# A change to a kernel

A Trainium2 kernel in raw Bass for eight cores. Each change is traced through the code before it is run; then its result is given, and at the end why.

## The inputs

The reference program's inputs, by name, type and shape, before any split over the cores:

~~~text
L0_attn_x: float32 [2, 2048, 512]
L0_attn_wq: float32 [2048, 512]
L0_attn_wk: float32 [512, 512]
L0_attn_wv: float32 [512, 512]
L0_attn_wo: float32 [512, 2048]
L0_ffn_w_up_q: int32 [2048, 512]
L0_ffn_w_up_scale: float32 [2048, 8]
L0_ffn_b_up: float32 [2048]
L0_ffn_w_up_lora_a: float32 [512, 16]
L0_ffn_w_up_lora_b: float32 [16, 2048]
L0_ffn_w_down_q: int32 [512, 2048]
L0_ffn_w_down_scale: float32 [512, 32]
L0_ffn_b_down: float32 [512]
L0_ffn_w_down_lora_a: float32 [2048, 16]
L0_ffn_w_down_lora_b: float32 [16, 512]
~~~

## The kernel

This version passes the check below. Parts that the changes do not touch are left out, as marked.

~~~python
from contextlib import ExitStack
import numpy as np
import concourse.bass as bass
from concourse import mybir
F32 = mybir.dt.float32
F32R = mybir.dt.float32r
I32 = mybir.dt.int32
ALU = mybir.AluOpType
ACT = mybir.ActivationFunctionType
NCORES = 8
P = 128
BATCH, SEQ, D = 2, 2048, 512
QUARTERS = NCORES // BATCH
OWN = SEQ // QUARTERS
PRE = SEQ - OWN
CHUNKS, OWN_CHUNKS = SEQ // P, OWN // P
PRE_CHUNKS = CHUNKS - OWN_CHUNKS
H, HKV, DH = 16, 4, 128
GROUP = H // HKV
KT = D // P
HALF = DH // 2
HID, RANK, QBLOCK = 2048, 16, 64
HT = HID // P
LN_EPS = 1e-5
# ... lines 25 to 33 stand in the diff
AHEAD = 6
Q_RING, O_RING = 4, 8
PIECES = [("k", kt) for kt in range(KT)] + [("v", kt) for kt in range(KT)] + [("q", hh) for hh in range(Q_RING)]
PROLOGUE_PIECES = [("q", 4), ("q", 5), ("o", 0), ("q", 6), ("o", 1), ("q", 7)]
# ... lines 38 to 44 left out
FFN_FIRST = len(PIECES)
# ... lines 46 to 50 left out
FFN_PIECES = []
for _side, _m in STEPS:
    if _side == "down":
        FFN_PIECES.append(("down", _m))
    elif _m % 2 == 0:
        FFN_PIECES += [("up", _m), ("up", _m + 1)]
PIECES += FFN_PIECES
PIECE = {name: p for p, name in enumerate(PIECES)}
RING = O_RING + Q_RING
def slot_of(p):
    kind, i = PIECES[p]
    if p >= FFN_FIRST:
        return FFN_SLOTS[(p - FFN_FIRST) % RING]
    if kind == "q":
        return i - Q_RING if i in (Q_RING, Q_RING + 1) else O_RING + i % Q_RING
    return {"k": i, "v": KT + i, "o": (i + 2) % O_RING}[kind]
FFN_SLOTS = [*range(O_RING, RING), *range(2, O_RING), 0, 1]
SLOT = [slot_of(p) for p in range(len(PIECES))]
# ... lines 69 to 74 stand in the diff
LORA_COLS = 2 * (D + HID)
LORA_ORDER = (0, 5, 9, 1, 6, 2, 7, 3, 8, 4)
LORA_LOADS = {4: (0, 1), 6: (2,), 7: (3,), 9: (4,), 10: (5,), 11: (6,), 13: (7,), 14: (8,)}
LORA_SPLITS = {5: (0,), 6: (1,), 8: (2,), 9: (3,), 10: (4,), 11: (5,), 13: (6,)}
LORA_LATE = {2: 7, 6: 8, 12: 9}
LORA_FIRST = 2 * W
POOL_TILES = 6
FIRST_UPS = 4
# ... lines 83 to 88 stand in the diff
H_RING = 4
TR_USES = [("x", 0)]
for _n in range(CHUNKS):
    TR_USES += [("x", _n + 1)] if _n + 1 < CHUNKS else []
    TR_USES += [("k", _n)] if _n >= PRE_CHUNKS else []
TR_USE = {name: u for u, name in enumerate(TR_USES)}
def rates():
    return np.exp2(np.float32(-8.0) * np.arange(1, H + 1, dtype=np.float32) / np.float32(H)).astype(np.float64)
def angles():
    inv = np.float32(1.0) / np.power(np.float32(10000.0), np.arange(0, DH, 2, dtype=np.float32) / np.float32(DH))
    return (np.arange(SEQ, dtype=np.float32)[:, None] * inv[None, :].astype(np.float32)).astype(np.float64)
def decay_tables():
    lam, r = rates(), np.arange(P, dtype=np.float64)
    far = PRE - 1 - np.arange(PRE, dtype=np.float64).reshape(PRE_CHUNKS, P)
# ... lines 103 to 110 left out
def first_live_heads():
    table = decay_tables()["c_k_decay"].reshape(P, CHUNKS - 1, HKV, GROUP)
    live = (table != 0.0).any(axis=0)
    assert not (live[:, :, :-1] & ~live[:, :, 1:]).any()
    return [[int(GROUP - live[n, g].sum()) for g in range(HKV)] for n in range(CHUNKS - 1)]
# ... lines 116 to 126 left out
    return sum(counts[kind](i) for kind, i in LN_STEPS[:LN_STEPS.index(step)])
# ... lines 128 to 139 left out
def program(nc, ctx, dram):
# ... lines 141 to 156 left out
    _, xt_own_r = area("xt_own", 2 * KT * OWN)
# ... lines 158 to 173 left out
    def w_full(p):
        return part(w_ring, (SLOT[p] * 2 + 1) * W, W)
# ... lines 176 to 195 left out
    ROTATED = 6144
# ... lines 197 to 199 left out
    vd = [split_tile(arena, arena_r, ROTATED + 5120 + u * 4 * W, 2 * W) for u in range(2)]
# ... lines 201 to 207 left out
    stage = [part(arena, i * W, W) for i in range(STAGES)]
# ... lines 209 to 222 left out
    w_loaded = [sem(f"w_loaded{i}") for i in range(RING)]
# ... lines 224 to 226 left out
    x_loaded = [sem(f"x_loaded{i}") for i in range(X_GROUPS)]
    ident_loaded, decays_loaded = sem("ident_loaded"), sem("decays_loaded")
    tok_tables_loaded = [sem(f"tok_tables_loaded{i}") for i in range(2)]
# ... lines 230 to 233 left out
    stage_loaded = [sem(f"stage_loaded{i}") for i in range(STAGES)]
    ln_chain, var_ready, std_ready, ln_ready = sem("ln_chain"), sem("var_ready"), sem("std_ready"), sem("ln_ready")
# ... lines 236 to 243 left out
    vd_ready, vd_hi_ready, vd_lo_ready = sem("vd_ready"), sem("vd_hi_ready"), sem("vd_lo_ready")
    sum_ready, sum_copied, sum_decayed = sem("sum_ready"), sem("sum_copied"), sem("sum_decayed")
# ... lines 246 to 255 left out
    stage_read_pool, stage_read = sem("stage_read_pool"), sem("stage_read")
# ... lines 257 to 262 left out
    def loads_until(p):
        return sum(16 if o < FFN_FIRST else 32 for o in range(p + 1) if SLOT[o] == SLOT[p])
    def multiplied(p):
        kind, i = PIECES[p]
        return {"k": (kproj_ready, CHUNKS), "v": (vproj_ready, CHUNKS), "q": (qproj_ready, i + 1),
# ... lines 268 to 274 stand in the diff
        else:
            eng.wait_ge(w_hi_ready, p + 1 - sum(o < p for o in HIGH_ON_DVE))
    def low_count(p, on_dve):
        return sum((o in LOW_ON_DVE) == on_dve for o in range(p + 1))
    def stage_used(eng, u):
        if u < POOL_TILES:
            eng.wait_ge(stage_read_pool, u + 1)
        else:
            eng.wait_ge(stage_read, u - POOL_TILES + 1)
    def lora_cols(col, count):
        first = LORA_ORDER.index(col // W) * W + col % W
        return slice(first, first + count)
    def lora_place(k):
        return lora[:, k * W:(k + 1) * W]
    def lora_needed(i):
        side, m = FFN_PIECES[i]
# ... lines 291 to 295 left out
        return max(LORA_ORDER.index(lhs // W), LORA_ORDER.index(rhs // W)) + 1
    def lora_rows(s):
        return slice(2 * RANK, STACK) if s * W < LORA_RHS["up"] else slice(0, RANK)
    def state_formed(eng, g, c):
        eng.wait_ge(sum_copied, c * HKV + HALF_ORDER.index(g) + 1)
# ... lines 301 to 304 left out
    def ln_group_of(n):
        return next(i for i, g in enumerate(LN_GROUPS) if n in g)
    def on_dve(i):
        return sum(j not in LN_ON_POOL for j in range(i + 1))
    def raw_x(n):
        return x_ring[n // 4 % 2][:, n % 4, :] if n < PRE_CHUNKS else x_own[:, n % OWN_CHUNKS, :]
    def normal_x(n):
        return x_ring[n // 4 % 2][:, n % 4, :] if n < CHUNKS else x1n[:, n % OWN_CHUNKS, :]
    def xt(n):
        if n < PRE_CHUNKS:
# ... lines 315 to 317 left out
    first_live = first_live_heads()
    starts_at = [next(n for n in range(CHUNKS - 1) if first_live[n][g] < GROUP) for g in range(HKV)]
    def live_col(n):
        if n >= PRE_CHUNKS:
            return 0
        return DH * next(g for g in range(HKV) if first_live[n][g] < GROUP)
    LATE_COLS = live_col(0)
    LATE_CHUNK = next(n for n in range(CHUNKS) if live_col(n) < LATE_COLS)
    def early(p):
        return slice(LATE_COLS if p < 2 * KT else 0, W)
# ... lines 328 to 335 stand in the diff
        assert starts_at[0] >= 3
        return bank_st[0] if n == 1 else bank_k
    def output_parts(c):
        return ((0, W),) if c < OWN_CHUNKS - 1 else ((0, W // 2), (W // 2, W))
    OUTPUTS = [(c, c0, c1) for c in range(OWN_CHUNKS) for c0, c1 in output_parts(c)]
    block = ctx.enter_context(nc.Block())
    @block.sync
    def _(sp):
        def load_piece(p):
            in_slot = [o for o in range(p) if SLOT[o] == SLOT[p]]
            if in_slot:
                sp.wait_ge(*multiplied(in_slot[-1]))
            if p < FFN_FIRST:
                cols = early(p)
                sp.dma_start(w_full(p)[:, cols], dram["w_attn"][p * P:(p + 1) * P, cols]).then_inc(w_loaded[SLOT[p]], 16)
            else:
                i = p - FFN_FIRST
                load_stage(i, dram["w_ffn"][i * P:(i + 1) * P, :], I32)
                for e in range(P // QBLOCK):
                    scales = dram["w_scale"][e:e + 1, i * W:(i + 1) * W].partition_broadcast(QBLOCK)
                    sp.dma_start(w_full(p)[e * QBLOCK:(e + 1) * QBLOCK, :], scales).then_inc(w_loaded[SLOT[p]], 16)
        def load_stage(u, source, dtype):
            if u >= STAGES:
                stage_used(sp, u - STAGES)
            elif u >= 2:
                sp.wait_ge(qd_ready, H if u == STAGES - 1 else H - GROUP)
            sp.dma_start(stage[u % STAGES][0:source.shape[0]].bitcast(dtype), source).then_inc(stage_loaded[u % STAGES], 16)
# ... lines 363 to 373 left out
        def load_q_decay(g):
            if g >= 2:
                sp.wait_ge(qd_ready, (g - 1) * GROUP)
            sp.dma_start(q_decay[g % 2].rearrange("p h i -> p (h i)"), dram["c_q_decay"][:, g * W:(g + 1) * W])\
              .then_inc(q_decay_loaded[g % 2], 16)
        def load_x(i):
            first, count = LN_GROUPS[i][0], len(LN_GROUPS[i])
            if 8 <= first < PRE_CHUNKS:
                sp.wait_ge(tr_ready, TR_USE["x", first - 7] + 1)
            rows = dram["x"][first * P:(first + count) * P, :].rearrange("(c p) d -> p c d", p=P)
            c = first % OWN_CHUNKS
# ... lines 385 to 391 stand in the diff
                  .then_inc(tok_tables_loaded[i], 16)
        load_x(0)
        sp.dma_start(ident, dram["c_ident"]).then_inc(ident_loaded, 16)
        for p in range(KT):
            load_piece(p)
# ... lines 397 to 404 stand in the diff
        load_x(3)
        load_tok_tables(1)
# ... lines 407 to 418 stand in the diff
        sp.dma_start(sin, dram["c_sin"]).then_inc(q_tables_loaded, 16)
        sp.wait_ge(tr_ready, TR_USE["x", CHUNKS - 1] + 1)
        for g in range(2):
# ... lines 422 to 425 left out
        for t in range(TASKS):
# ... lines 427 to 437 left out
            if t == 10:
                sp.wait_ge(q_scaled, H)
                sp.wait_ge(q_rotated, H)
                for i in range(STAGES):
                    load_piece(FFN_FIRST + i)
            if t == 13:
                for i in range(STAGES, FFN_AHEAD):
                    load_piece(FFN_FIRST + i)
        for i in range(FFN_AHEAD, len(FFN_PIECES)):
# ... lines 447 to 452 left out
        for i, (c, c0, c1) in enumerate(OUTPUTS):
            sp.wait_ge(out_ready, i + 1)
            sp.dma_start(dram["out"][c * P:(c + 1) * P, c0:c1], out_sb[c][:, c0:c1]).then_inc(out_stored, 16)
        sp.wait_ge(out_stored, 16 * len(OUTPUTS))
    @block.tensor
    def _(pe):
# ... lines 459 to 466 left out
        def transpose_k(n):
# ... lines 468 to 470 left out
            for g in range(HKV):
                mm = pe.transpose(bank_tr[u % 2][:, g * P:(g + 1) * P], k_tok[n % 2][2][:, g * DH:(g + 1) * DH], ident)
            mm.then_inc(tr_ready, 1)
        def project_by_token(out, n, first, kts=range(KT)):
            hi, lo = xt(n)
            c0 = live_col(n)
            for kt in kts:
# ... lines 478 to 481 left out
                mm = split_product(pe, out[:, c0:W], (hi[:, kt, :], lo[:, kt, :]), weight(first + kt, c0, W),
                                   kt == 0, kt == KT - 1)
# ... lines 484 to 489 left out
        def values(n):
            if 1 <= n <= PRE_CHUNKS:
                pe.wait_ge(v_copied, n)
# ... lines 493 to 510 stand in the diff
        def query(hh):
            p = PIECE["q", hh]
            weights_ready(pe, p)
# ... lines 514 to 521 left out
            for kt in range(KT):
                mm = split_product(pe, bank_q[hh][:, :], weight(p, kt * DH, (kt + 1) * DH),
                                   (xt_own_hi[:, kt, :], xt_own_lo[:, kt, :]), kt == 0, kt == KT - 1)
            mm.then_inc(qproj_ready, 1)
        def scores(t):
# ... lines 527 to 531 left out
            pe.wait_ge(q_lo_ready, (g + 1) * GROUP)
            cols = slice(c * P, (c + 1) * P)
            lhs = (kt_own_hi[:, g, cols], kt_own_lo[:, g, cols])
            s = q_slot(g * GROUP)
            q_hi, q_lo = (q_tile_r[:, s:s + GROUP, j, cols] for j in (0, 1))
            out = bank_sc[:, :].rearrange("p (h i) -> p h i", h=GROUP)
            split_product(pe, out, lhs, (q_hi, q_lo), True, True).then_inc(sc_ready, 1)
        def from_state(t):
            g, c = divmod(t, OWN_CHUNKS)
            pe.wait_ge(qd_ready, (g + 1) * GROUP)
# ... lines 542 to 548 left out
        def from_chunk(t):
# ... lines 550 to 557 left out
            pr_hi, pr_lo, _ = pr_tile[t % 2]
# ... lines 559 to 607 left out
        def up(m, first=0, last=OWN_CHUNKS):
# ... lines 609 to 618 left out
            cols = slice(first * P, last * P)
# ... lines 620 to 625 left out
        def down(m):
# ... lines 627 to 631 left out
            for c in range(OWN_CHUNKS):
                if m == 0 and c >= 2:
                    pe.wait_ge(h_ready, c + 1)
                h = tuple(a[:, c * P:(c + 1) * P] for a in h_tile[m % H_RING][:2])
# ... lines 636 to 641 left out
        def warm_up_clock(count):
            for _ in range(count):
# ... lines 644 to 649 left out
        project_by_token(bank_v, 0, KT, range(KT // 2))
        transpose_x(1)
        project_by_token(bank_v, 0, KT, range(KT // 2, KT)).then_inc(vproj_ready, 1)
# ... lines 653 to 663 stand in the diff
            if n + 1 < CHUNKS:
# ... lines 665 to 673 stand in the diff
            query(hh)
        scores(0)
        for t in range(TASKS):
# ... lines 677 to 692 left out
        o_project(TASKS - 1, 0, GROUP // 2)
        transpose_x1(1)
        lora_product(4)
        o_project(TASKS - 1, GROUP // 2, GROUP)
# ... lines 697 to 711 left out
    def _(dve):
        def statistics(i):
            group = LN_GROUPS[i]
            base = ln_chain_before(("statistics", i))
            if group[0] < CHUNKS:
                dve.wait_ge(x_loaded[i], 16)
            else:
                dve.wait_ge(y_added, group[-1] - CHUNKS + 1)
            for n in group:
                dve.bn_stats(ln_stats[:, n, :], raw_x(n)).then_inc(ln_chain, 1)
            dve.wait_ge(ln_chain, base + len(group))
            for n in group:
                dve.bn_aggr(ln_mv[:, n, :], ln_stats[:, n, :]).then_inc(ln_chain, 1)
            if i in LN_ON_POOL:
                return
            dve.wait_ge(ln_chain, base + 2 * len(group))
            cols = slice(group[0], group[-1] + 1)
            dve.tensor_scalar(ln_ve[:, cols], ln_mv[:, cols, 1], LN_EPS, None, ALU.add).then_inc(var_ready, 1)
        def norm_scale(i):
            group = LN_GROUPS[i]
            base = ln_chain_before(("scale", i))
            cols, count = slice(group[0], group[-1] + 1), len(group)
            dve.wait_ge(std_ready, on_dve(i))
            dve.wait_ge(var_ready, on_dve(i))
            dve.reciprocal(ln_r0[:, cols], ln_std[:, cols]).then_inc(ln_chain, 1)
            dve.wait_ge(ln_chain, base + 1)
            for n in group:
                r0 = ln_r0[:, n:n + 1]
                dve.tensor_scalar(ln_t1[:, n:n + 1], ln_ve[:, n:n + 1], r0, r0, ALU.mult, ALU.mult).then_inc(ln_chain, 1)
            dve.wait_ge(ln_chain, base + 1 + count)
            dve.tensor_scalar(ln_t0[:, cols], ln_t1[:, cols], -0.5, 1.5, ALU.mult, ALU.add).then_inc(ln_chain, 1)
            dve.wait_ge(ln_chain, base + 2 + count)
            for n in group:
                dve.tensor_scalar(ln_rstd[:, n:n + 1], ln_t0[:, n:n + 1], ln_r0[:, n:n + 1], None, ALU.mult)\
                   .then_inc(ln_chain, 1)
            dve.wait_ge(ln_chain, base + 2 + 2 * count)
            for n in group:
                ins = dve.tensor_scalar(ln_nmr[:, n:n + 1], ln_mv[:, n, 0:1], ln_rstd[:, n:n + 1], -1.0,
                                        ALU.mult, ALU.mult)
            ins.then_inc(ln_ready, 1)
        def high_weight(p):
            dve.wait_ge(w_loaded[SLOT[p]], loads_until(p))
            cols = early(p)
            dve.tensor_copy(w_hi(p)[:, cols], w_full(p)[:, cols]).then_inc(w_hi_dve, 1)
        def low_weight(p):
            high_part_made(dve, p)
            lo, full, hi = (t[:, early(p)] for t in (w_lo(p), w_full(p), w_hi(p)))
            dve.tensor_tensor(lo, full, hi.bitcast(F32), ALU.subtract).then_inc(w_lo_dve, 1)
        def low_of_transposed(name):
# ... lines 761 to 763 left out
            if kind == "x":
                hi, lo = xt(n)
            else:
                cols = slice(n % OWN_CHUNKS * P, (n % OWN_CHUNKS + 1) * P)
# ... lines 768 to 778 stand in the diff
                return ap[:, c0:W].rearrange("p (h a i) -> p h a i", h=heads, a=2)
            def table(t, *lead):
                ap = t[:, n, :]
                for _ in lead:
                    ap = ap.unsqueeze(1)
                return ap.to_broadcast([P, *lead, HALF])
            src, dst, other = halves(key_bank(n)[:, :]), halves(k_tok[n % 2][2]), halves(rot_b(n))
            dve.tensor_tensor(dst, src, table(cos_tok, heads, 2), ALU.mult)
            dve.scalar_tensor_tensor(other[:, :, 0, :], src[:, :, 1, :], -1.0, table(sin_tok, heads), ALU.mult, ALU.mult)
            dve.tensor_tensor(other[:, :, 1, :], src[:, :, 0, :], table(sin_tok, heads), ALU.mult).then_inc(k_rotated, 1)
        def low_keys(n):
            dve.wait_ge(k_hi_ready, n + 1)
            if n >= PRE_CHUNKS:
# ... lines 792 to 800 stand in the diff
            dve.wait_ge(v_hi_ready, OWN_CHUNKS)
            dve.tensor_tensor(v_own_lo[:, c, :], bank_v[:, :], v_own_hi[:, c, :].bitcast(F32), ALU.subtract)\
               .then_inc(v_lo_dve, 1)
        def decay_sums(c, u):
            if c == 0 and u == 0:
                dve.wait_ge(decays_loaded, 32)
            for g in HALVES[u]:
                dve.wait_ge(sum_copied, c * HKV + HALF_ORDER.index(g) + 1)
                s = bank_st[g][:, :].rearrange("p (h e) -> p h e", e=DH)
                dec = block_decay[:, g * GROUP:(g + 1) * GROUP].unsqueeze(2).to_broadcast([P, GROUP, DH])
                dve.tensor_tensor(s, s, dec, ALU.mult).then_inc(sum_decayed, 1)
        def scale_query(hh):
# ... lines 813 to 817 left out
            dve.tensor_tensor(q, q, cos, ALU.mult).then_inc(q_scaled, 1)
# ... lines 819 to 823 left out
        def low_query(hh):
            dve.wait_ge(q_hi_ready, hh + 1)
            hi, lo = q_tile_r[:, q_slot(hh), 0, :], q_tile_r[:, q_slot(hh), 1, :]
            dve.tensor_tensor(lo, bank_q[hh][:, :], hi.bitcast(F32), ALU.subtract).then_inc(q_lo_ready, 1)
        def decay_query(hh):
            g, h = divmod(hh, GROUP)
# ... lines 830 to 836 left out
            dve.tensor_tensor(qd, q, dec, ALU.mult).then_inc(qd_ready, 1)
        def mask_scores(t):
# ... lines 839 to 842 left out
            dve.tensor_tensor(bank_sc[:, :], bank_sc[:, :], mask[g % 2], ALU.mult).then_inc(masked, 1)
        def low_scores(t):
            dve.wait_ge(pr_hi_ready, t + 1)
            hi, lo, _ = pr_tile[t % 2]
            dve.tensor_tensor(lo, bank_sc[:, :], hi.bitcast(F32), ALU.subtract).then_inc(pr_lo_ready, 1)
        def low_output(t):
            dve.wait_ge(o_hi_ready, t + 1)
            hi, lo, _ = o_tile[t % 2]
            dve.tensor_tensor(lo, bank_ob[:, :], hi.bitcast(F32), ALU.subtract).then_inc(o_lo_ready, 1)
# ... lines 852 to 864 stand in the diff
        def low_x1(c):
            dve.wait_ge(x1t_hi_ready, c + 1)
            cols = slice(c * P, (c + 1) * P)
            dve.tensor_tensor(xt_own_lo[:, :, cols], by_kt(bank_tr[c % 2][:, :]), xt_own_hi[:, :, cols].bitcast(F32),
                              ALU.subtract).then_inc(x1t_lo_ready, 1)
        def high_hidden(m):
            dve.wait_ge(h_ready, m + 1)
            hi, _, full = h_tile[m % H_RING]
            dve.tensor_copy(hi, full).then_inc(h_hi_ready, 1)
        dve.memset(warm_up[:, 0:1], 1.0).then_inc(warm, 1)
        dve.memset(minus_center, -CENTER).then_inc(warm, 1)
# ... lines 876 to 879 left out
        statistics(0)
        norm_scale(0)
        low_weight(0)
# ... lines 883 to 918 stand in the diff
            if n + 4 < CHUNKS:
                if n % 2 == 0:
# ... lines 921 to 926 stand in the diff
            rotate_keys(n)
            decay_sums(n - PRE_CHUNKS - 1, 1)
            low_decayed(n - 1, 1)
# ... lines 930 to 934 left out
            if n < CHUNKS - 1:
                low_keys(n)
# ... lines 937 to 949 left out
        for t in range(TASKS):
            hh = t + AHEAD
            late = Q_SLOTS < hh <= H and (hh - 1) % GROUP == 0
# ... lines 953 to 969 left out
            if t == 13:
                add_output(0)
                statistics(X_GROUPS)
            if t == 14:
                norm_scale(X_GROUPS)
                whole_weight(1)
                add_output(1)
                statistics(X_GROUPS + 1)
        norm_scale(X_GROUPS + 1)
        whole_weight(2)
        add_output(2)
        statistics(X_GROUPS + 2)
# ... lines 982 to 985 left out
        statistics(X_GROUPS + 3)
        norm_scale(X_GROUPS + 2)
        norm_scale(X_GROUPS + 3)
        whole_weight(4)
# ... lines 990 to 1000 stand in the diff
            dve.tensor_tensor(out_sb[c][:, c0:c1], bank_acc[c][:, c0:c1], x_own[:, c, c0:c1], ALU.add)\
               .then_inc(out_ready, 1)
    @block.scalar
    def _(act):
        def root(i):
            cols = slice(LN_GROUPS[i][0], LN_GROUPS[i][-1] + 1)
            act.wait_ge(ln_chain, ln_chain_before(("statistics", i)) + 2 * len(LN_GROUPS[i]))
            act.activation(ln_std[:, cols], ln_mv[:, cols, 1], ACT.Sqrt, bias=ln_eps[:, 0:1]).then_inc(std_ready, 1)
        def normalize(n):
            i = ln_group_of(n)
            if i in LN_ON_POOL:
                act.wait_ge(ln_ready_pool, LN_ON_POOL.index(i) + 1)
            else:
                act.wait_ge(ln_ready, on_dve(i))
            if PRE_CHUNKS <= n < CHUNKS:
# ... lines 1016 to 1018 left out
        def high_weight(p):
            if p < FFN_FIRST:
                act.wait_ge(w_loaded[SLOT[p]], loads_until(p))
            else:
                act.wait_ge(wf_ready, p - FFN_FIRST + 1)
            cols = early(p)
            act.copy(w_hi(p)[:, cols], w_full(p)[:, cols]).then_inc(w_hi_ready, 1)
        def high_of_transposed(name):
# ... lines 1027 to 1029 left out
            if kind == "x":
                hi = xt(n)[0]
                if 2 <= n < PRE_CHUNKS:
                    act.wait_ge(vproj_ready, n - 1)
            else:
                hi = kt_own_hi[:, :, n % OWN_CHUNKS * P:(n % OWN_CHUNKS + 1) * P]
            act.copy(hi, by_kt(bank_tr[u % 2][:, :])).then_inc(tr_hi_ready, 1)
        def high_keys(n):
            act.wait_ge(k_added, n + 1)
            hi, _, full = (t[:, live_col(n):W] for t in k_tok[n % 2])
            act.copy(hi, full).then_inc(k_hi_ready, 1)
        def copy_values(n):
# ... lines 1042 to 1060 stand in the diff
            if hh == 0:
                act.wait_ge(k_added, CHUNKS)
            if hh >= 2:
                act.wait_ge(q_added, hh - 1)
            lo, hi = slice(0, HALF), slice(HALF, DH)
            act.copy(rot_b(hh)[lo], bank_q[hh][hi, :])
            act.copy(rot_b(hh)[hi], bank_q[hh][lo, :]).then_inc(q_swapped, 1)
        def high_query(hh):
            act.wait_ge(q_added, hh + 1)
            if hh >= Q_SLOTS:
                act.wait_ge(sc_ready, (hh // GROUP - 1) * OWN_CHUNKS)
# ... lines 1072 to 1086 left out
        def center_stage(i):
            u = i
            act.wait_ge(stage_loaded[u % STAGES], (u // STAGES + 1) * 16)
            act.activation(stage[u % STAGES], stage[u % STAGES].bitcast(I32), ACT.Identity, bias=minus_center)\
               .then_inc(stage_centered, 1)
        def prepare(i):
            high_weight(FFN_FIRST + i)
# ... lines 1094 to 1106 left out
        act.activation(warm_up[:, 1:2], warm_up[:, 0:1], ACT.Sqrt)
        root(0)
        high_weight(0)
        normalize(0)
# ... lines 1111 to 1154 stand in the diff
                high_of_transposed(("k", n))
            if n < CHUNKS - 2:
                normalize(n + 2)
            if 7 <= n < 11:
                high_weight(2 * KT + n - 7)
        for u in range(2):
            copy_sums(OWN_CHUNKS - 1, u)
        for hh in range(AHEAD):
# ... lines 1163 to 1167 left out
            high_weight(PIECE[PROLOGUE_PIECES[hh]])
        high_query(AHEAD - 1)
        for t in range(TASKS):
            for name in STEP_PIECES[t]:
                high_weight(PIECE[name])
# ... lines 1173 to 1206 left out
        for i, (side, m) in enumerate(STEPS):
            if side == "up":
                hidden(m)
            if i + FFN_AHEAD - 1 < len(FFN_PIECES):
                prepare(i + FFN_AHEAD - 1)
# ... lines 1212 to 1214 left out
    def _(pool):
        def low_weight(p):
            high_part_made(pool, p)
            lo, full, hi = (t[:, early(p)] for t in (w_lo(p), w_full(p), w_hi(p)))
            pool.tensor_tensor(lo, full, hi.bitcast(F32), ALU.subtract).then_inc(w_lo_pool, 1)
        def norm_scale(i):
            group = LN_GROUPS[i]
            k, cols, count = LN_ON_POOL.index(i) + 1, slice(group[0], group[-1] + 1), len(group)
            eps, power, zero = ln_eps[:, 0:count], ln_power[:, 0:count], ln_zero[:, 0:count]
            pool.wait_ge(ln_chain, ln_chain_before(("statistics", i)) + 2 * count)
            pool.tensor_tensor(ln_ve[:, cols], ln_mv[:, cols, 1], eps, ALU.add).then_inc(ln_ve_pool, 1)
            pool.wait_ge(ln_ve_pool, k)
            pool.tensor_tensor(ln_rstd[:, cols], ln_ve[:, cols], power, ALU.pow).then_inc(ln_rstd_pool, 1)
            pool.wait_ge(ln_rstd_pool, k)
            pool.tensor_tensor(ln_t0[:, cols], ln_mv[:, cols, 0], ln_rstd[:, cols], ALU.mult).then_inc(ln_mr_pool, 1)
            pool.wait_ge(ln_mr_pool, k)
            pool.tensor_tensor(ln_nmr[:, cols], zero, ln_t0[:, cols], ALU.subtract).then_inc(ln_ready_pool, 1)
        def add_keys(n):
            pool.wait_ge(k_rotated, n + 1)
# ... lines 1234 to 1247 stand in the diff
                heads = slice((g % 2 + 1) * GROUP - live, (g % 2 + 1) * GROUP)
                v = v_tok[n % 2][:, g * DH:(g + 1) * DH].unsqueeze(1).to_broadcast([P, live, DH])
                dec = k_decay[:, n, (g + 1) * GROUP - live:(g + 1) * GROUP].unsqueeze(2).to_broadcast([P, live, DH])
                ins = pool.tensor_tensor(dst[:, heads, :], v, dec, ALU.mult)
            ins.then_inc(vd_ready, 1)
        def low_values(n):
            c = n - PRE_CHUNKS
            pool.wait_ge(v_hi_ready, c + 1)
            pool.tensor_tensor(v_own_lo[:, c, :], v_tok[n % 2], v_own_hi[:, c, :].bitcast(F32), ALU.subtract)\
                .then_inc(v_lo_pool, 1)
        def turn_query(hh):
# ... lines 1259 to 1261 left out
            pool.tensor_tensor(rot_b(hh), rot_b(hh), sin, ALU.mult).then_inc(q_rotated, 1)
        def low_lora(k):
            pool.wait_ge(lora_hi_ready, k + 1)
            rows = lora_rows(LORA_ORDER[k])
            lo = lora_place(k)[rows]
            pool.tensor_tensor(lo, lora_stage[k % 2][rows], lo.bitcast(F32), ALU.subtract).then_inc(lora_lo_ready, 1)
            pool.wait_ge(lora_lo_ready, k + 1)
        def scale_weight(i):
            p, u = FFN_FIRST + i, i
            pool.wait_ge(stage_centered, i + 1)
            pool.wait_ge(w_loaded[SLOT[p]], loads_until(p))
            pool.tensor_tensor(w_full(p), stage[u % STAGES], w_full(p), ALU.mult).then_inc(stage_read_pool, 1)
        def low_hidden(m):
            pool.wait_ge(h_hi_ready, m + 1)
            hi, lo, full = h_tile[m % H_RING]
            pool.tensor_tensor(lo, full, hi.bitcast(F32), ALU.subtract).then_inc(h_lo_ready, 1)
        def residual(c):
            pool.wait_ge(xn_ready, CHUNKS + c + 1)
            pool.wait_ge(b_down_loaded, 16)
            pool.tensor_tensor(x_own[:, c, :], x_own[:, c, :], b_down, ALU.add).then_inc(res_ready, 1)
        pool.wait_ge(warm, 6)
        pool.wait_ge(ln_ready, 1)
# ... lines 1284 to 1307 stand in the diff
                norm_scale(ln_group_of(n + 3))
            if 7 <= n < 11:
                low_weight(2 * KT + n - 7)
        for hh in range(AHEAD):
            turn_query(hh)
            low_weight(PIECE[PROLOGUE_PIECES[hh]])
        for t in range(TASKS):
            for name in STEP_PIECES[t]:
                low_weight(PIECE[name])
# ... lines 1317 to 1325 left out
            if t in (12, 13):
                scale_weight((t - 12) * 2)
                scale_weight((t - 12) * 2 + 1)
        for i in range(FFN_AHEAD - 1):
            if i == STAGES:
                scale_weight(4)
                scale_weight(5)
            low_weight(FFN_FIRST + i)
        for i, (side, m) in enumerate(STEPS):
# ... lines 1335 to 1338 left out
            if i in LORA_LATE:
                pool.wait_ge(h_lo_ready, sum(s == "up" for s, _ in STEPS[:i + 1]))
                pool.wait_ge(w_lo_pool, low_count(FFN_FIRST + i + FFN_AHEAD - 1, False))
# ... lines 1342 to 1395 left out
~~~

## The check

Each version is built for the chip and then run in the instruction-level simulator with its race detector on. The run must end, and the outputs must be finite and agree with the reference within bounds. A version can fail by a data race, a semaphore race, a deadlock, NaN or inf, wrong values, a read of memory that it has not written, or a refusal by the build. The simulator fills memory that was never written with NaN and refuses most reads of bytes that still belong to an earlier tile. The race detector takes semaphore waits and drains, with what follows from them, as order. Queue order serves between TensorE's matmuls and transposes, except in the row-tile case below; on another engine it does not order a compute instruction's write after an earlier compute instruction's read, whatever the distance. It also counts as data races, when nothing orders them, two engines on one PSUM bank and 32-partition quadrant, reads included; two matmuls from different row tiles of one tiling mode into one bank and quadrant; and two Pool instructions in which different Q7 cores both read or both write the same 16 partitions, the cores being counted from each operand's start partition. A wait on an engine's compute instruction covers its earlier compute instructions. Most reads of SBUF or PSUM bytes last written under another tensor's name are refused, padding included.

## Change 1, to the kernel above

~~~diff
--- before.py
+++ after.py
@@ -25,9 +25,9 @@
 W = 512
 TASKS = HKV * OWN_CHUNKS
 LN_CHUNKS = CHUNKS + OWN_CHUNKS
-X_GROUPS = 1 + CHUNKS // 2
-LN_GROUPS = ((0,), (1,)) + tuple((n, n + 1) for n in range(2, CHUNKS, 2)) + tuple((n,) for n in range(CHUNKS, LN_CHUNKS))
-LN_ON_POOL = (3, 4, 5)
+X_GROUPS = 2 + CHUNKS // 2
+LN_GROUPS = ((0,), (1,), (2,), (3,)) + tuple((n, n + 1) for n in range(4, CHUNKS, 2)) + tuple((n,) for n in range(CHUNKS, LN_CHUNKS))
+LN_ON_POOL = (4, 5, 6)
 LN_STEPS = [(kind, i) for i in range(len(LN_GROUPS)) for kind in ("statistics", "scale")
             if kind == "statistics" or i not in LN_ON_POOL]
 LN_STEPS[-3:-1] = LN_STEPS[-2:-4:-1]
@@ -69,6 +69,7 @@
 CENTER = 7.5
 HALVES = ((2, 3), (0, 1))
 HALF_ORDER = [g for half in HALVES for g in half]
+PREFIX_UNITS = ((2,), (3,), (0, 1))
 STAGES = 4
 SLICE_TILES = W // P
 STACK = 3 * RANK
@@ -83,6 +84,7 @@
 WARM_UPS = (6, 4)
 PAIR_COLS = 2 * P
 FFN_AHEAD = 6
+SCALE_AHEAD = 2
 LORA_LHS = {"up": 0, "down": D}
 LORA_RHS = {"up": D + HID, "down": D + 2 * HID}
 Q_SLOTS = 2 * GROUP
@@ -268,7 +270,7 @@
                 "o": (yb_ready, (i // GROUP + 1) * OWN_CHUNKS), "up": (up_ready, i // 2 * 2 + 2),
                 "down": (down_done, i + 1)}[kind]
     HIGH_ON_DVE = (1,)
-    LOW_ON_DVE = (0, 1, 4, 5, 7)
+    LOW_ON_DVE = (0, 1, 3, 6, 7)
     def high_part_made(eng, p):
         if p in HIGH_ON_DVE:
             eng.wait_ge(w_hi_dve, HIGH_ON_DVE.index(p) + 1)
@@ -328,8 +330,16 @@
     late_hi, late_lo, late_full = (
         w[:, 0:2 * KT * 2 * W].rearrange("p (s j c) -> p s j c", s=2 * KT, j=2)[:, :, j, 0:LATE_COLS]
         for w, j in ((w_ring_r, 0), (w_ring_r, 1), (w_ring, 1)))
-    def live_vd(n, u):
-        return DH * next(h for h in range(2 * GROUP) if h % GROUP >= first_live[n][HALVES[u][h // GROUP]])
+    def units(n):
+        return PREFIX_UNITS if n < PRE_CHUNKS else HALVES
+    def unit_of(n, g):
+        return next(i for i, unit in enumerate(units(n)) if g in unit)
+    def units_until(n, i=-1):
+        return sum(len(units(m)) for m in range(n)) + range(len(units(n)))[i] + 1
+    def unit_vd(n, i):
+        unit = units(n)[i]
+        live = [(g % 2 * GROUP + first_live[n][g]) * DH for g in unit if first_live[n][g] < GROUP]
+        return vd[0 if unit[0] in HALVES[0] else 1], slice(live[0], (unit[-1] % 2 + 1) * W)
     def q_slot(hh):
         return hh % Q_SLOTS
     def key_bank(n):
@@ -385,7 +395,7 @@
             dst = (x_own if first >= PRE_CHUNKS else x_ring[first // 4 % 2])[:, c:c + count, :]
             sp.dma_start(dst, rows).then_inc(x_loaded[i], 16)
         def load_tok_tables(i):
-            chunks = slice(0, 4) if i == 0 else slice(4, CHUNKS)
+            chunks = slice(0, 2) if i == 0 else slice(2, CHUNKS)
             cols = slice(chunks.start * HALF, chunks.stop * HALF)
             for t, name in ((cos_tok, "c_cos_tok"), (sin_tok, "c_sin_tok")):
                 sp.dma_start(t[:, chunks, :].rearrange("p n i -> p (n i)"), dram[name][:, cols])\
@@ -397,8 +407,7 @@
         load_x(1)
         for p in range(KT, 2 * KT):
             load_piece(p)
-            if p == KT + 1:
-                load_tok_tables(0)
+        load_tok_tables(0)
         load_x(2)
         sp.dma_start(k_decay.rearrange("p n h -> p (n h)"), dram["c_k_decay"]).then_inc(decays_loaded, 16)
         sp.dma_start(block_decay, dram["c_block_decay"]).then_inc(decays_loaded, 16)
@@ -407,12 +416,13 @@
         late = dram["w_attn"][0:2 * KT * P, 0:LATE_COLS].rearrange("(s p) c -> p s c", p=P)
         sp.dma_start(late_full, late).then_inc(late_loaded, 16)
         load_x(4)
+        load_x(5)
         for i in range(ln_group_of(PRE_CHUNKS), X_GROUPS):
             load_x(i)
         for p in range(2 * KT, RING):
             load_piece(p)
         sp.dma_start(b_up, dram["b_up"]).then_inc(ffn_tables_loaded, 16)
-        for i in range(5, ln_group_of(PRE_CHUNKS)):
+        for i in range(6, ln_group_of(PRE_CHUNKS)):
             load_x(i)
         sp.wait_ge(tr_ready, TR_USE["x", PRE_CHUNKS - 1] + 1)
         sp.dma_start(cos, dram["c_cos"]).then_inc(q_tables_loaded, 16)
@@ -493,18 +503,20 @@
             if n > PRE_CHUNKS:
                 pe.wait_ge(v_hi_ready, n - PRE_CHUNKS)
             project_by_token(bank_v, n, KT).then_inc(vproj_ready, 1)
-        def state_sums(n, halves=(0, 1)):
+        def state_sums(n, groups=HALF_ORDER):
             pe.wait_ge(k_lo_ready, n + 1)
             k_hi, k_lo, _ = k_tok[n % 2]
-            for u in halves:
-                pe.wait_ge(vd_lo_ready, 2 * n + u + 1)
+            for i, unit in enumerate(units(n)):
+                if unit[0] not in groups:
+                    continue
+                pe.wait_ge(vd_lo_ready, units_until(n, i))
                 if n >= PRE_CHUNKS:
-                    pe.wait_ge(sum_decayed, (n - PRE_CHUNKS) * HKV + 2 * u + 2)
-                for g in HALVES[u]:
+                    pe.wait_ge(sum_decayed, (n - PRE_CHUNKS) * HKV + HALF_ORDER.index(unit[-1]) + 1)
+                for g in unit:
                     if first_live[n][g] == GROUP:
                         continue
                     cols, c0 = slice(g * DH, (g + 1) * DH), first_live[n][g] * DH
-                    v = tuple(t[:, g % 2 * W + c0:(g % 2 + 1) * W] for t in vd[u][:2])
+                    v = tuple(t[:, g % 2 * W + c0:(g % 2 + 1) * W] for t in vd[0 if g in HALVES[0] else 1][:2])
                     mm = split_product(pe, bank_st[g][:, c0:W], (k_hi[:, cols], k_lo[:, cols]), v,
                                        n == starts_at[g], n >= PRE_CHUNKS - 1, skip_group_check=True)
                 mm.then_inc(sum_ready, 1)
@@ -653,11 +665,11 @@
         keys(1)
         values(1)
         transpose_x(2)
-        state_sums(0, (0,))
+        state_sums(0, HALVES[0])
         keys(2)
-        state_sums(0, (1,))
+        state_sums(0, HALVES[1])
+        values(2)
         transpose_x(3)
-        values(2)
         state_sums(1)
         for n in range(3, CHUNKS):
             keys(n)
@@ -665,9 +677,9 @@
                 transpose_x(n + 1)
             values(n)
             if n >= PRE_CHUNKS:
-                state_sums(n - 1, (0,))
+                state_sums(n - 1, HALVES[0])
                 transpose_k(n)
-                state_sums(n - 1, (1,))
+                state_sums(n - 1, HALVES[1])
             else:
                 state_sums(n - 1)
         for hh in range(AHEAD):
@@ -768,11 +780,11 @@
                 hi, lo = kt_own_hi[:, :, cols], kt_own_lo[:, :, cols]
             dve.tensor_tensor(lo, by_kt(bank_tr[u % 2][:, :]), hi.bitcast(F32), ALU.subtract).then_inc(tr_lo_ready, 1)
         def rotate_keys(n):
-            if n in (0, 4):
-                dve.wait_ge(tok_tables_loaded[n // 4], 32)
+            if n in (0, 2):
+                dve.wait_ge(tok_tables_loaded[n // 2], 32)
             dve.wait_ge(kproj_ready, n + 1)
             if n >= 2:
-                dve.wait_ge(sum_ready, 2 * (n - 1))
+                dve.wait_ge(sum_ready, units_until(n - 2))
             c0 = live_col(n)
             heads = HKV - c0 // DH
             def halves(ap):
@@ -792,9 +804,10 @@
                 dve.wait_ge(tr_ready, TR_USE["k", n] + 1)
             hi, lo, full = (t[:, live_col(n):W] for t in k_tok[n % 2])
             dve.tensor_tensor(lo, full, hi.bitcast(F32), ALU.subtract).then_inc(k_lo_ready, 1)
-        def low_decayed(n, u):
-            dve.wait_ge(vd_hi_ready, 2 * n + u + 1)
-            hi, lo, full = (t[:, live_vd(n, u):2 * W] for t in vd[u])
+        def low_decayed(n, i):
+            dve.wait_ge(vd_hi_ready, units_until(n, i))
+            tile, cols = unit_vd(n, i)
+            hi, lo, full = (t[:, cols] for t in tile)
             dve.tensor_tensor(lo, full, hi.bitcast(F32), ALU.subtract).then_inc(vd_lo_ready, 1)
         def low_last_values():
             c = OWN_CHUNKS - 1
@@ -852,13 +865,14 @@
         def add_output(c):
             dve.wait_ge(yb_ready, TASKS - OWN_CHUNKS + c + 1)
             dve.tensor_tensor(x_own[:, c, :], x_own[:, c, :], bank_y[c][:, :], ALU.add).then_inc(y_added, 1)
+        def scale_weight(i):
+            p, u = FFN_FIRST + i, i
+            dve.wait_ge(stage_loaded[u % STAGES], (u // STAGES + 1) * 16)
+            dve.wait_ge(w_loaded[SLOT[p]], loads_until(p))
+            dve.scalar_tensor_tensor(w_full(p), stage[u % STAGES].bitcast(I32), CENTER, w_full(p), ALU.subtract, ALU.mult)\
+               .then_inc(stage_read, 1)
         def whole_weight(i):
             p, u = FFN_FIRST + i, i
-            if i >= POOL_TILES:
-                dve.wait_ge(stage_loaded[u % STAGES], (u // STAGES + 1) * 16)
-                dve.wait_ge(w_loaded[SLOT[p]], loads_until(p))
-                dve.scalar_tensor_tensor(w_full(p), stage[u % STAGES].bitcast(I32), CENTER, w_full(p), ALU.subtract, ALU.mult)\
-                   .then_inc(stage_read, 1)
             stage_used(dve, u)
             dve.wait_ge(lora_ready, i + 1)
             dve.tensor_tensor(w_full(p), bank_lora[i % 2][:, :], w_full(p), ALU.add).then_inc(wf_ready, 1)
@@ -883,36 +897,39 @@
         high_weight(1)
         low_weight(1)
         low_of_transposed(("x", 0))
+        low_weight(3)
         statistics(1)
         norm_scale(1)
-        low_weight(4)
-        low_weight(5)
-        rotate_keys(0)
+        low_weight(6)
         low_weight(7)
         low_of_transposed(("x", 1))
+        rotate_keys(0)
         statistics(2)
         norm_scale(2)
         low_keys(0)
         low_decayed(0, 0)
+        low_decayed(0, 1)
         low_of_transposed(("x", 2))
+        low_decayed(0, 2)
+        statistics(3)
         rotate_keys(1)
-        low_decayed(0, 1)
-        statistics(3)
+        norm_scale(3)
+        low_decayed(1, 0)
+        low_decayed(1, 1)
+        low_keys(1)
         rotate_keys(2)
-        low_decayed(1, 0)
-        low_keys(1)
+        low_decayed(1, 2)
         low_of_transposed(("x", 3))
-        low_decayed(1, 1)
+        statistics(4)
         low_keys(2)
-        statistics(4)
         for n in range(3, PRE_CHUNKS + 1):
+            low_decayed(n - 1, 0)
+            low_decayed(n - 1, 1)
             rotate_keys(n)
-            for u in range(2):
-                low_decayed(n - 1, u)
+            low_decayed(n - 1, 2)
             low_of_transposed(("x", n + 1))
             if n == PRE_CHUNKS:
                 low_of_transposed(("k", n))
-            low_keys(n)
             if n == 3:
                 dve.wait_ge(late_hi_ready, 1)
                 dve.tensor_tensor(late_lo, late_full, late_hi.bitcast(F32), ALU.subtract).then_inc(late_lo_ready, 1)
@@ -921,6 +938,7 @@
                     statistics(ln_group_of(n + 4))
                 elif ln_group_of(n + 3) not in LN_ON_POOL:
                     norm_scale(ln_group_of(n + 3))
+            low_keys(n)
         for n in range(PRE_CHUNKS + 1, CHUNKS):
             decay_sums(n - PRE_CHUNKS - 1, 0)
             low_decayed(n - 1, 0)
@@ -990,11 +1008,15 @@
         low_x1(2)
         low_x1(3)
         whole_weight(5)
+        for i in range(POOL_TILES, FFN_AHEAD + SCALE_AHEAD):
+            scale_weight(i)
         for i, (side, m) in enumerate(STEPS):
             if side == "up":
                 high_hidden(m)
             if i + FFN_AHEAD < len(FFN_PIECES):
                 whole_weight(i + FFN_AHEAD)
+            if i + FFN_AHEAD + SCALE_AHEAD < len(FFN_PIECES):
+                scale_weight(i + FFN_AHEAD + SCALE_AHEAD)
         dve.wait_ge(res_ready, OWN_CHUNKS)
         for i, (c, c0, c1) in enumerate(OUTPUTS):
             dve.wait_ge(acc_ready, c + 1)
@@ -1042,19 +1064,21 @@
             act.wait_ge(vproj_ready, n + 1)
             if n < CHUNKS - 1:
                 if n >= 2:
-                    act.wait_ge(vd_ready, 2 * (n - 1))
+                    act.wait_ge(vd_ready, units_until(n - 2))
                 if n >= PRE_CHUNKS + 2:
                     act.wait_ge(v_lo_pool, n - PRE_CHUNKS - 1)
                 act.copy(v_tok[n % 2][:, live_col(n):W], bank_v[:, live_col(n):W]).then_inc(v_copied, 1)
             if n >= PRE_CHUNKS:
                 act.copy(v_own_hi[:, n - PRE_CHUNKS, :], bank_v[:, :]).then_inc(v_hi_ready, 1)
-        def high_decayed(n, u):
-            act.wait_ge(vd_ready, 2 * n + u + 1)
-            hi, _, full = (t[:, live_vd(n, u):2 * W] for t in vd[u])
+        def high_decayed(n, i):
+            act.wait_ge(vd_ready, units_until(n, i))
+            tile, cols = unit_vd(n, i)
+            hi, _, full = (t[:, cols] for t in tile)
             act.copy(hi, full).then_inc(vd_hi_ready, 1)
         def copy_sums(c, u):
             for g in HALVES[u]:
-                act.wait_ge(sum_ready, 2 * (PRE_CHUNKS - 1 + c) + u + 1)
+                n = PRE_CHUNKS - 1 + c
+                act.wait_ge(sum_ready, units_until(n, unit_of(n, g)))
                 act.copy(state(g, c), bank_st[g][:, :]).then_inc(sum_copied, 1)
         def swap_query(hh):
             act.wait_ge(qproj_ready, hh + 1)
@@ -1111,44 +1135,49 @@
         high_weight(2)
         high_of_transposed(("x", 0))
         high_weight(3)
+        high_weight(4)
         root(1)
-        high_weight(4)
         high_weight(5)
+        high_weight(6)
         normalize(1)
-        high_weight(6)
         high_weight(7)
         high_of_transposed(("x", 1))
         copy_values(0)
         high_keys(0)
         root(2)
         high_decayed(0, 0)
+        high_decayed(0, 1)
         normalize(2)
+        high_decayed(0, 2)
+        copy_values(1)
         high_of_transposed(("x", 2))
-        copy_values(1)
-        high_decayed(0, 1)
+        high_decayed(1, 0)
+        root(3)
+        high_decayed(1, 1)
+        high_keys(1)
         normalize(3)
+        high_decayed(1, 2)
+        copy_values(2)
         high_of_transposed(("x", 3))
-        high_decayed(1, 0)
-        high_keys(1)
-        high_decayed(1, 1)
-        copy_values(2)
         high_keys(2)
         normalize(4)
         for n in range(3, CHUNKS):
             if n > PRE_CHUNKS:
                 copy_sums(n - PRE_CHUNKS - 1, 0)
-            high_decayed(n - 1, 0)
-            if n > PRE_CHUNKS:
+                high_decayed(n - 1, 0)
                 copy_sums(n - PRE_CHUNKS - 1, 1)
-            high_decayed(n - 1, 1)
+                high_decayed(n - 1, 1)
+            else:
+                for i in range(len(PREFIX_UNITS)):
+                    high_decayed(n - 1, i)
             if n % 2 == 1 and n + 3 < CHUNKS and ln_group_of(n + 3) not in LN_ON_POOL:
                 root(ln_group_of(n + 3))
             if n < CHUNKS - 1:
                 high_of_transposed(("x", n + 1))
-            copy_values(n)
             if n == 3:
                 act.wait_ge(late_loaded, 16)
                 act.copy(late_hi, late_full).then_inc(late_hi_ready, 1)
+            copy_values(n)
             if n < CHUNKS - 1:
                 high_keys(n)
             if n >= PRE_CHUNKS:
@@ -1234,14 +1263,15 @@
             c0 = live_col(n)
             k = k_tok[n % 2][2][:, c0:W]
             pool.tensor_tensor(k, k, rot_b(n)[:, c0:W], ALU.add).then_inc(k_added, 1)
-        def decay_values(n, u):
+        def decay_values(n, i):
             pool.wait_ge(v_copied, n + 1)
             if n == 0:
                 pool.wait_ge(decays_loaded, 32)
+            unit = units(n)[i]
             if n >= 1:
-                pool.wait_ge(sum_ready, 2 * (n - 1) + u + 1)
-            dst = vd[u][2].rearrange("p (h e) -> p h e", e=DH)
-            for g in HALVES[u]:
+                pool.wait_ge(sum_ready, units_until(n - 1, unit_of(n - 1, unit[-1])))
+            dst = (vd[0] if unit[0] in HALVES[0] else vd[1])[2].rearrange("p (h e) -> p h e", e=DH)
+            for g in unit:
                 live = GROUP - first_live[n][g]
                 if live == 0:
                     continue
@@ -1284,24 +1314,22 @@
         for p in range(KT):
             if p not in LOW_ON_DVE:
                 low_weight(p)
-        pool.wait_ge(ln_ready, 2)
         for p in range(KT, 2 * KT):
             if p not in LOW_ON_DVE:
                 low_weight(p)
         add_keys(0)
-        for u in range(2):
-            decay_values(0, u)
+        for i in range(3):
+            decay_values(0, i)
         decay_values(1, 0)
+        decay_values(1, 1)
         add_keys(1)
-        decay_values(1, 1)
-        norm_scale(3)
+        decay_values(1, 2)
+        norm_scale(4)
         for n in range(2, CHUNKS):
-            if 2 < n <= PRE_CHUNKS:
-                pool.wait_ge(vd_lo_ready, 2 * (n - 1) + 1)
             add_keys(n)
             if n < CHUNKS - 1:
-                for u in range(2):
-                    decay_values(n, u)
+                for i in range(len(units(n))):
+                    decay_values(n, i)
             if PRE_CHUNKS <= n < CHUNKS - 1:
                 low_values(n)
             if n % 2 == 1 and n + 3 < CHUNKS and ln_group_of(n + 3) in LN_ON_POOL:
~~~

### Trace

1. Hunks in order.
   - LN: X_GROUPS becomes 10. LN_GROUPS splits (2,3) into (2,) and (3,). LN_ON_POOL becomes (4,5,6).
   - PREFIX_UNITS: three value units per prefix chunk instead of two halves. SCALE_AHEAD = 2.
   - LOW_ON_DVE becomes (0,1,3,6,7).
   - live_vd is replaced by units, unit_of, units_until and unit_vd, on the vd tiles.
   - SP: token tables split at chunk 2 and load later; load_x calls are renumbered.
   - PE: state_sums goes per unit (vd_lo_ready, sum_ready, bank_st); values(2) precedes transpose_x(3).
   - DVE: rotate_keys, low_decayed, a split scale_weight, a reordered prologue and prefix loop.
   - ACT: copy_values, high_decayed and copy_sums counts, a reordered prologue.
   - Pool: decay_values per unit, norm_scale(4) in place of norm_scale(3), a ln_ready wait and a vd_lo_ready wait removed.

2. Unit counts. CHUNKS = 16 and PRE_CHUNKS = 12. units_until(0,0) = 1, units_until(0) = 3, units_until(11,0) = 34, units_until(11) = 36, units_until(12,0) = 37. PE's `if unit[0] not in groups: continue` with HALVES[0] = (2,3) takes units (2,) and (3,); with HALVES[1] it takes (0,1). So sum_ready rises 1, 2, 3 for chunk 0. Pool, ACT and DVE each walk units 0, 1, 2 through chunk 11, then two units each for 12 to 14. The four counters agree.

3. Can a vd tile be overwritten early? Units (2,) and (3,) share vd[0]: unit_vd gives (3,) columns up to 1024 and (2,) columns up to 512, so they are disjoint. Chunk 1 unit 0 waits sum_ready ≥ units_until(0,0) = 1, after PE used chunk 0's columns of g = 2. At the border, chunk 12 unit (2,3) waits unit_of(11,3) = 1, so 35, which covers both earlier units. PE's use waited vd_lo_ready, so the ACT and DVE reads of `full` are finished too. That closes.

4. state_sums at chunk 12: `HALF_ORDER.index(unit[-1]) + 1` is 2 for (2,3) and 4 for (0,1), the same as 2*u+2. copy_sums(0) waits 34, 35, 36, 36 for g = 2, 3, 0, 1, each the unit that finished that bank. Right.

5. Weights. DVE calls low_weight 0, 1, 3, 6, 7 in ascending order; Pool takes 2, 4, 5. ACT makes 0, 2, 3, 4, 5, 6, 7, and low_weight(3) waits w_hi_ready ≥ 4 − 1 = 3, which is ACT's third copy. No mismatch.

6. Prologue order. Pool runs decay 0/0..2, 1/0, 1/1, add_keys(1), 1/2. Unit 1/2 waits sum_ready 3; PE reaches it after keys(2), with vd_lo_ready 3 from DVE's `low_decayed(0, 2)`. DVE's low_keys(1) follows ACT's high_keys(1), which needs add_keys(1); that precedes 1/2 on Pool. No cycle shows. The removed wait before add_keys: add_keys still waits k_rotated, and rotate_keys(n) waits units_until(n-2) and follows low_keys(n-1) and, in the new order, low_decayed(n-1, 0), so the removed line ordered nothing that these do not.

7. LN groups with numbers: 0 = (0), 1 = (1), 2 = (2), 3 = (3), 4 = (4,5), 5 = (6,7), 6 = (8,9), 7 = (10,11), 8 = (12,13), 9 = (14,15). SP loads x 0 to 5, then 8 and 9, then range(6, 8). All are loaded.

8. Is every group's statistics issued? The DVE prologue calls statistics(0), (1), (2), (3), (4). Then the loop says `if n % 2 == 0:` followed by `statistics(ln_group_of(n + 4))`.
   - n = 3 is odd; the elif asks ln_group_of(6) = 5, which is in LN_ON_POOL, so nothing is issued.
   - n = 4 issues ln_group_of(8) = 6.
   - n = 6 issues 7, n = 8 issues 8, n = 10 issues 9.
   - n = 12 fails `n + 4 < CHUNKS`.

   Group 5, chunks 6 and 7, is never issued. Before the change group 4 was (6,7), so statistics(4) in the prologue supplied it; now statistics(4) covers (4,5). The hunk line numbers leave no omitted line between low_keys(2) and the end of this loop. Lines 876 to 879 are left out, but they sit ahead of statistics(0) and the change does not touch them.

9. Follow it on Pool. At the end of n = 3, n + 3 = 6 gives group 5 in LN_ON_POOL, so norm_scale(5) runs `pool.wait_ge(ln_chain, ln_chain_before(("statistics", i)) + 2 * count)`. LN_STEPS lists statistics for every group, so with B = ln_chain_before of statistics 5, the wait is B + 4. ln_chain stands at exactly B after statistics(4).

10. Can later increments lift it? At n = 4 DVE runs statistics(6). Its base is B + 4, since the table counts the four increments of the missing group. It issues two bn_stats, bringing ln_chain to B + 2, then `dve.wait_ge(ln_chain, base + len(group))` asks B + 6. DVE itself is the producer of ln_chain and stops there. Pool's B + 4 is not met either. Neither wait can be met by any printed increment.

11. Does DVE get stuck somewhere earlier instead? Either way Pool is held at B + 4, so add_keys(4) never runs and ACT's high_keys(4) waits k_added 5; normalize(6) waits a ln_ready_pool increment from norm_scale(5). PE, ACT and SP then starve.

12. Remaining places. Token tables: rotate_keys waits tables 0 at n = 0 and 1 at n = 2, covering slices 0:2 and 2:16. Scale-ahead: pieces 6 and 7 are scaled first, then i + 8 after each whole_weight(i + 6), so whole_weight(6) finds stage_read 1. The SP loads for later pieces are partly left out; those lines come long after step 10.

13. Weighing. The unit counts close and no race shows before the stall. The renumbered groups leave statistics(5) uncalled, while ln_chain_before and Pool's norm_scale(5) count it. This holds on every schedule: Pool waits at chunk 3 and DVE on its own counter at chunk 4. The forecast is a deadlock.

Verdict before the run: it deadlocks (chance of passing: 3 in 100).

### Result

The version deadlocked.

~~~text
DeadlockException: Deadlock detected!
simulate(): machine quiescent with 20 timeline(s) still parked — deadlock:
  core 0 I-138: parked on SemWait { wait: SyncWait { sync_type: semaphore, id: 153, ant_name: Some("tr_ready"), wait_mode: sem_ge_imm, wait_value: Some(12), wait_reg: None }, receive_overhead_ns: 0 }
  core 0 I-2787: parked on SemWait { wait: SyncWait { sync_type: semaphore, id: 144, ant_name: Some("ln_chain"), wait_mode: sem_ge_imm, wait_value: Some(34), wait_reg: None }, receive_overhead_ns: 7 }
  core 0 I-3696: parked on SemWait { wait: SyncWait { sync_type: semaphore, id: 159, ant_name: Some("k_added"), wait_mode: sem_ge_imm, wait_value: Some(5), wait_reg: None }, receive_overhead_ns: 8 }
[cut]
~~~

## Trying a fix

Steps 8 to 10 found it. By likely counts, B is 28, so `ln_chain` 34 is DVE's own wait in `statistics(6)`; `k_added` 5 is ACT's, `tr_ready` 12 SP's. Pool's 32 would fall in the cut part. `statistics(5)` must follow `statistics(4)` before the loop.

~~~diff
--- before.py
+++ after.py
@@ -923,4 +923,5 @@
         statistics(4)
         low_keys(2)
+        statistics(5)
         for n in range(3, PRE_CHUNKS + 1):
             low_decayed(n - 1, 0)
~~~

With group 5 issued, `ln_chain` reaches B + 4 before `statistics(6)`, so both its base and Pool's `norm_scale(5)` are met, and DVE's calls follow the order of `LN_STEPS`. SP loads chunks 6 and 7 in `load_x(5)` with no wait on compute ahead of it, so the new call brings no cycle. The risk is a second fault behind the stall: the dropped Pool waits, the split units at the border, or the scale-ahead pieces against left-out loads. Chance of passing: 82 in 100.

The patched version passed the check.

The run confirms that the missing call was the whole stall: the patched version passed, though it was not run on a chip. The patch cures the fault and gives up no part of the change. The call could as well stand directly after `statistics(4)`, since DVE increments `ln_chain` nowhere between the two places. The try says that it must stand before the loop, which is too strict: the counts only ask that it come after `statistics(4)` and before `statistics(6)`, which the loop issues at n = 4, so by the code a call in the pass of n = 3 would serve too. That placement was not run. The count B = 28 rests on a count table that is partly left out, which the try marks as likely.

## Why change 1 failed

The rule comes from the code: `ln_chain_before` gives each wait a running count over `LN_STEPS`, which lists statistics for every group, so each group's call must be issued, in that order. Before the change (6, 7) was group 4, and the prologue's last call supplied it.

The deadlock does not rest on a checker's view. No printed instruction supplies the missing count, so a chip would likely hang too, though that was not run.

The trace in hindsight. Step 8 decided it, by running the loop's `ln_group_of(n + 4)` against the prologue's calls; steps 9 and 10 turned the gap into counts. The message settles the DVE wait of step 10 and the ACT wait of step 11. Pool's wait is not among the printed lines and follows from the code. The patched version keeps the unit counts, weight order and scale-ahead of steps 2 to 6 and 12, and the simulator accepted them together. Step 12 left the later SP loads open, as they stand partly in left-out lines; the passing run raised nothing against them.

To carry over. When a change splits or renumbers groups whose work is issued partly by literal index in a prologue and partly by a formula in a loop, list every group's call once, and compare it with the running count that the waits use.
